# A change to a kernel

A Trainium2 kernel in raw Bass. Each change is traced through the code before it is run; then its result is given, and at the end why.

## The inputs

From the reference program:

~~~python
kernel_name = 'mk_decoder_preln_d4_seqx_r4_38baa7'
~~~

The reference program's inputs, by name, type and shape:

~~~text
x: float32 [16, 128, 256]
ctx_768: float32 [16, 128, 192]
L0_attn_Wq: float32 [256, 256]
L0_attn_bq: float32 [256]
L0_attn_Wk: float32 [256, 256]
L0_attn_bk: float32 [256]
L0_attn_Wv: float32 [256, 256]
L0_attn_bv: float32 [256]
L0_attn_Wo: float32 [256, 256]
L0_attn_bo: float32 [256]
L0_xattn_Wq: float32 [256, 256]
L0_xattn_bq: float32 [256]
L0_xattn_Wk: float32 [192, 256]
L0_xattn_bk: float32 [256]
L0_xattn_Wv: float32 [192, 256]
L0_xattn_bv: float32 [256]
L0_xattn_Wo: float32 [256, 256]
L0_xattn_bo: float32 [256]
L0_xattn_ln_gamma: float32 [256]
L0_xattn_ln_beta: float32 [256]
L0_ffn_Wr: float32 [256, 32]
L0_ffn_br: float32 [32]
L0_ffn_Wg_s: float32 [256, 128]
L0_ffn_bg_s: float32 [128]
L0_ffn_Wu_s: float32 [256, 128]
L0_ffn_bu_s: float32 [128]
L0_ffn_Wd_s: float32 [128, 256]
L0_ffn_bd_s: float32 [256]
L0_ffn_Wg: float32 [32, 256, 128]
L0_ffn_bg: float32 [32, 128]
L0_ffn_Wu: float32 [32, 256, 128]
L0_ffn_bu: float32 [32, 128]
L0_ffn_Wd: float32 [32, 128, 256]
L0_ffn_bd: float32 [32, 256]
L1_attn_W_q: float32 [256, 256]
L1_attn_W_k: float32 [256, 256]
L1_attn_W_v: float32 [256, 256]
L1_attn_W_o: float32 [256, 256]
L1_attn_centers: float32 [16, 64, 16]
L1_attn_log_scales: float32 [16, 64]
L1_attn_amplitudes: float32 [16, 64]
L1_xattn_Wq: float32 [256, 1024]
L1_xattn_Wk: float32 [192, 1024]
L1_xattn_Wv: float32 [192, 1024]
L1_xattn_Wo: float32 [1024, 256]
L1_xattn_bo: float32 [256]
L1_ffn_w_gate: float32 [1024, 256]
L1_ffn_w_up: float32 [1024, 256]
L1_ffn_w_down: float32 [256, 1024]
L2_attn_norm_w: float32 [256]
L2_attn_out_w_blk: float32 [256, 512]
L2_attn_out_b_blk: float32 [256]
L2_attn_f_in_w: float32 [1288, 256]
L2_attn_f_conv_w: float32 [768, 4]
L2_attn_f_conv_b: float32 [768]
L2_attn_f_dt_bias: float32 [8]
L2_attn_f_A_log: float32 [8]
L2_attn_f_D: float32 [8]
L2_attn_f_gnorm_w: float32 [512]
L2_attn_f_out_w: float32 [256, 512]
L2_attn_b_in_w: float32 [1288, 256]
L2_attn_b_conv_w: float32 [768, 4]
L2_attn_b_conv_b: float32 [768]
L2_attn_b_dt_bias: float32 [8]
L2_attn_b_A_log: float32 [8]
L2_attn_b_D: float32 [8]
L2_attn_b_gnorm_w: float32 [512]
L2_attn_b_out_w: float32 [256, 512]
L2_xattn_Wq: float32 [256, 512]
L2_xattn_Wk: float32 [192, 512]
L2_xattn_Wv: float32 [192, 512]
L2_xattn_Wout: float32 [512, 256]
L2_xattn_bout: float32 [256]
L2_ffn_Wg: float32 [256, 8]
L2_ffn_W1: float32 [8, 256, 512]
L2_ffn_W2: float32 [8, 512, 256]
L3_attn_proj_w: float32 [256, 256]
L3_attn_proj_b: float32 [256]
L3_attn_wq: float32 [16, 16, 16]
L3_attn_wk: float32 [16, 16, 16]
L3_xattn_Wq: float32 [256, 512]
L3_xattn_Wk: float32 [192, 512]
L3_xattn_Wv: float32 [192, 512]
L3_xattn_Wo: float32 [512, 256]
L3_xattn_bo: float32 [256]
L3_ffn_W_fc: float32 [1024, 256]
L3_ffn_b_fc: float32 [1024]
L3_ffn_A_fc: float32 [16, 256]
L3_ffn_B_fc: float32 [1024, 16]
L3_ffn_W_proj: float32 [256, 1024]
L3_ffn_b_proj: float32 [256]
L3_ffn_A_proj: float32 [16, 1024]
L3_ffn_B_proj: float32 [256, 16]
~~~

## The kernel

This version passes the check below. Parts that the changes do not touch are left out, as marked.

~~~python
from contextlib import ExitStack, contextmanager
import itertools
from itertools import count
import numpy as np
import concourse.bass as bass
from concourse import mybir
F32 = mybir.dt.float32
BF16 = mybir.dt.bfloat16
F32R = mybir.dt.float32r
I32 = mybir.dt.int32
ALU = mybir.AluOpType
ACT = mybir.ActivationFunctionType
# ... lines 13 to 17 left out
GROUP = 4
# ... lines 19 to 28 left out
class Core:
    def __init__(self, nc, w):
        self.nc, self.w = nc, w
        self.turn = self.count = self.names = self.due = 0
        self.side, self.coming, self.issued, self.mine = "left", [], [0, 0], 1
@contextmanager
def phase(k, title, signals):
    nc = k.nc
    mine, other = k.banks[k.turn], k.banks[1 - k.turn]
    k.turn = 1 - k.turn
# ... lines 39 to 117 left out
def land_part(k, late=()):
    part = Part("land", "late")
    @part.sync
    def _(sp, s):
        for dst, src in late:
            sp.dma_start(dst, src).then_inc(s["late"], 16)
        if late:
            sp.wait_ge(s["late"], 16 * len(late))
# ... lines 126 to 225 left out
        last = nc.vector.bn_stats(k.stats[:, j, :], source(j))
    link(last)
    for j in range(GROUP):
        last = nc.vector.bn_aggr(k.moments[:, j, :], k.stats[:, j, :])
# ... lines 230 to 235 left out
def norm_part(k, g, dst, banks=(0, 1), all_tokens=None):
    nc = k.nc
    part = Part("norm", "step measured rooted normed turned")
# ... lines 239 to 306 left out
def l0_attn(k):
    nc = k.nc
    n = "L0_attn_"
    HEADS = 4
    with ExitStack() as stack:
# ... lines 312 to 360 left out
        for s_ in slots:
            here = list(jobs_of(s_))
            g_, step_ = norm_of(s_)
            if step_ is not None and step_ >= 2:
                here.append(("x", g_, step_ - 2))
# ... lines 366 to 369 left out
        names = ("sided scored step peaked exped summed scaled turned copied mixed taken projected added biased made act_took dve_took "
                 "measured rooted normed")
        with phase(k, "attention", names) as (block, s_):
# ... lines 373 to 381 left out
            def _(pe):
# ... lines 383 to 414 left out
                def turn(b, r):
                    pe.wait_ge(s_["scaled"], 4 * b + r + 1)
                    if 4 * b + r >= 2:
                        pe.wait_ge(s_["copied"], 4 * b + r - 1)
                    for i in range(HEADS):
                        last = nc.tensor.transpose(turned_bank(r)[:, sl(i)], attn_w[:, b % 2, r, i, :], k.ident[:, :])
                    last.then_inc(s_["turned"], 1)
# ... lines 422 to 439 left out
                for s in slots:
# ... lines 441 to 444 left out
                    if here:
                        turn(s, 0)
                        turn(s, 1)
# ... lines 448 to 453 left out
                    if here:
                        turn(s, 2)
                        turn(s, 3)
# ... lines 457 to 464 left out
            def _(dve):
# ... lines 466 to 495 left out
                def add(b):
                    dve.wait_ge(s_["projected"], b + 1)
                    dve.wait_ge(s_["biased"], b // GROUP + 1)
# ... lines 499 to 590 left out
            def _(pool):
                def bias(g):
                    x = k.x[:, sl(g, GROUP), :]
                    nc.gpsimd.tensor_tensor(x, x, bo[:, :].unsqueeze(1).broadcast_to([P, GROUP, DIM]), ALU.add).then_inc(s_["biased"], 1)
# ... lines 595 to 607 left out
def cross_attention(k, layer, heads, wo_name, bo_name, kept=None, ternary_ahead=False):
    nc = k.nc
    W = heads * 64
# ... lines 611 to 614 left out
    with ExitStack() as stack:
# ... lines 616 to 641 left out
        def is_unit(n):
            return 0 <= n < UNITS
# ... lines 644 to 657 left out
        def norm_in(s):
            half, step = (s + 9) // GROUP, (s + 9) % GROUP
            return (half // PB, step) if half % PB == 0 and half // PB < GROUPS and half // PB > 2 // (PB + 1) else (None, None)
# ... lines 661 to 666 left out
        names = ("scored read step exped summed scaled turned copied mixed taken query_made query_took double_made "
                 "first_took second_took projected added measured rooted normed xturned x_took biased ")
        names += "keys_in0 keys_in1 values_in0 values_in1 wo_in" if kept is not None else "sized spread spread_read"
        SIZED, SPREAD, ROUNDING = (10, 12), 16, range(18, 30, 2)
        with phase(k, "cross", names) as (block, s_):
# ... lines 672 to 687 left out
            def _(pe):
# ... lines 689 to 748 left out
                def turn(n):
                    for side in range(2):
                        pe.wait_ge(s_["scaled"], 2 * n + side + 1)
                        if n >= 1:
                            pe.wait_ge(s_["copied"], 2 * n - 1 + side)
                        for i in range(4):
                            last = nc.tensor.transpose(turned_bank(side)[:, sl(i)], attn_w[:, n % 2, side, i, :], k.ident[:, :])
                        last.then_inc(s_["turned"], 1)
# ... lines 757 to 810 left out
                for s in slots:
                    if is_unit(s + 1):
                        score(s + 1)
                    if is_unit(s):
                        turn(s)
# ... lines 816 to 821 left out
                    g, step = norm_in(s)
                    if g is not None and step >= 2:
                        turn_x(g, step - 2)
                    if is_unit(s - 1):
                        project(s - 1)
                    if is_unit(s):
                        mix(s)
            @block.vector
            def _(dve):
# ... lines 831 to 877 left out
                def add(n):
                    half, g, p, j = place(n)
                    dve.wait_ge(s_["projected"], n + 1)
                    dve.wait_ge(s_["biased"], g + 1)
# ... lines 882 to 891 left out
                for s in slots:
                    if is_unit(s + 1):
# ... lines 894 to 897 left out
                    if is_unit(s + 1):
                        for side in range(2):
                            sum_up(s + 1, side)
                    g, step = norm_in(s)
# ... lines 902 to 905 left out
                    if is_unit(s - 1):
# ... lines 907 to 910 left out
            def _(act):
# ... lines 912 to 953 left out
                for s in slots:
                    if is_unit(s - 1):
                        take(s - 1)
                    if is_unit(s):
                        for side in range(2):
                            copy(s, side)
                    if is_unit(s + 1):
# ... lines 961 to 963 left out
                    if is_unit(s + 1):
# ... lines 965 to 967 left out
                    g, step = norm_in(s)
# ... lines 969 to 973 left out
            def _(pool):
                def bias(g):
                    pool.wait_ge(s_["normed"], GROUP * (g + 1))
                    x = k.x[:, sl(g, GROUP), :]
                    nc.gpsimd.tensor_tensor(x, x, bo[:, :].unsqueeze(1).broadcast_to([P, GROUP, DIM]), ALU.add).then_inc(s_["biased"], 1)
# ... lines 979 to 986 left out
                for s in slots:
                    if is_unit(s + 1):
                        for side in range(2):
                            scale(s + 1, side)
                    g, step = norm_in(s)
# ... lines 992 to 1053 left out
def empty_phase(k):
    with phase(k, "turn", "none") as (block, s):
        pass
def l0_xattn(k):
    nc = k.nc
    n = "L0_xattn_"
    HEADS = 4
    LENGTHS, OUTER, INNER = slice(0, 2 * GROUP), slice(2 * GROUP, 3 * GROUP), slice(3 * GROUP, 4 * GROUP)
    with ExitStack() as stack:
# ... lines 1063 to 1099 left out
        def jobs_of(s):
            g, jj = group_of(s), step_of(s)
            first, second, late = (), (), []
            if in_group(g):
# ... lines 1104 to 1107 left out
                else:
                    first, second = ("k", g, 0), ("k", g, 1)
                    late += [("q", g, 0), ("q", g, 1)]
            if jj < 2 and in_group(g + 1):
                late.append(("x", g + 1, jj))
            return first, second, late
# ... lines 1114 to 1132 left out
        names = ("loaded step scored peaked exped summed scaled turned copied mixed taken projected yed made act_took dve_took "
                 "squared rooted inverted normed united k_united resided pool_step outer_normed outered cleared expert")
        with phase(k, "attention", names) as (block, s_):
# ... lines 1136 to 1144 left out
            def _(pe):
# ... lines 1146 to 1193 left out
                def turn(b, r):
                    pe.wait_ge(s_["scaled"], 4 * b + r + 1)
                    if 4 * b + r >= 2:
                        pe.wait_ge(s_["copied"], 4 * b + r - 1)
                    for i in range(HEADS):
                        last = nc.tensor.transpose(turned_bank(r)[:, sl(i)], attn_w[:, b % 2, r, i, :], k.ident[:, :])
                    last.then_inc(s_["turned"], 1)
# ... lines 1201 to 1218 left out
                for s in slots:
                    first, second, late = jobs_of(s)
# ... lines 1221 to 1224 left out
                    if here:
                        turn(s, 0)
                        turn(s, 1)
# ... lines 1228 to 1235 left out
                    if here:
                        turn(s, 2)
                        turn(s, 3)
# ... lines 1239 to 1245 left out
                    for job in late:
# ... lines 1247 to 1250 left out
            def _(dve):
# ... lines 1252 to 1360 left out
                for s in slots:
                    first, second, late = jobs_of(s)
# ... lines 1363 to 1393 left out
                    for job in late:
# ... lines 1395 to 1407 left out
            def _(act):
# ... lines 1409 to 1435 left out
                for s in slots:
                    first, second, late = jobs_of(s)
# ... lines 1438 to 1453 left out
                    for job in late:
# ... lines 1455 to 1465 left out
            def _(pool):
                g_ = nc.gpsimd
                link = Link(pool, s_["pool_step"])
                def unite(s, g):
# ... lines 1470 to 1472 left out
                    g_.tensor_tensor(unit[:, :, 0, :], qk[:, :, 0, :], inverse[:, 0:2 * GROUP:2].unsqueeze(2).broadcast_to([P, GROUP, DIM]),
                                     ALU.mult).then_inc(s_["united"], 1)
                def reside(g):
                    if g >= 2:
                        pool.wait_ge(s_["yed"], GROUP * (g - 1))
                    g_.tensor_tensor(resid[g % 2][:, :, :], qk[:, :, 0, :], bo[:, :].unsqueeze(1).broadcast_to([P, GROUP, DIM]),
                                     ALU.add).then_inc(s_["resided"], 1)
                def outer(g, part):
                    whole = y[g % 2][:, :, :]
                    if part == 0:
                        pool.wait_ge(s_["outer_normed"], GROUP * (g + 1))
                        link(g_.tensor_tensor(whole, whole, gamma[:, :].unsqueeze(1).broadcast_to([P, GROUP, DIM]), ALU.mult))
                    elif part == 1:
                        link(g_.tensor_tensor(whole, whole, beta[:, :].unsqueeze(1).broadcast_to([P, GROUP, DIM]), ALU.add))
                    else:
                        x = k.x[:, sl(g, GROUP), :]
                        g_.tensor_tensor(x, x, whole, ALU.add).then_inc(s_["outered"], 1)
# ... lines 1490 to 1496 left out
                for half in range(2):
                    g_.memset(v[half][:, :, :, :, :], 0.0).then_inc(s_["cleared"], 1)
                all_loaded(pool)
                for kept, source in zip(k.last_y[1:], (gamma, beta)):
                    g_.tensor_copy(kept[:, :, :].rearrange("p a b -> p (a b)"), source[:, :])
                for s in slots:
                    for b, half in ((s, 1), (s + 1, 0)):
                        if 0 <= b < BATCH:
                            pool.wait_ge(s_["summed"], 2 * b + half + 1)
                            for r in (2 * half, 2 * half + 1):
                                w = attn_w[:, b % 2, r, :, :]
                                g_.tensor_tensor(w, w, share[:, b % 2, r, :].unsqueeze(2).broadcast_to([P, HEADS, P]),
# ... lines 1509 to 1515 left out
def l0_ffn(k):
# ... lines 1517 to 1531 left out
    with ExitStack() as stack:
# ... lines 1533 to 1536 left out
        before = sb(k, stack, "before", [P, P])
# ... lines 1538 to 1557 left out
        which, which_now = sb(k, stack, "which", [P, 8, TOP], mybir.dt.uint32), sb(k, stack, "which_now", [P, 8 * TOP])
# ... lines 1559 to 1625 left out
        with phase(k, "experts", names) as (block, s), ExitStack() as more:
# ... lines 1627 to 1687 left out
            def _(pe):
# ... lines 1689 to 1731 left out
                def turn(m):
                    if m == 0:
                        for job in (("choose", 2), ("own", 1)):
                            job_taken(pe, job)
                    if m % BATCHED == 0:
                        count = min(BATCHED, ALL - m)
                        if m <= BEGIN[2] < m + count:
                            job_taken(pe, ("own", 2))
                        _, values = nc.values_load_multi_w_load_instructions(
                            owner[0:1, m:m + count], engines=[mybir.EngineType.PE], min_val=0, max_val=E - 1,
                            skip_runtime_bounds_check_because="the owners are clamped to the last expert")
                        expert_of.update({m + j: value for j, value in enumerate(values)})
                    pe.wait_ge(s[f"read{m % 4}"], 16 * (m // 4 + 1))
                    if m >= 2:
                        pe.wait_ge(s["tile_copied"], m - 1)
                    for kt in range(KD):
                        last = nc.tensor.transpose(turned_bank(m)[:, sl(kt)], tile_in[:, m % 4, sl(kt)], k.ident[:, :])
                    last.then_inc(s["tile_turned"], 1)
                def up(u):
# ... lines 1751 to 1779 left out
                for u in range(-3, UNITS):
# ... lines 1781 to 1783 left out
                    if is_tile(u + 3):
                        turn(u + 3)
                    if 0 <= u + 2 < UNITS:
                        up(u + 2)
# ... lines 1788 to 1838 left out
            def _(dve):
                v = nc.vector
                link = Link(dve, s["step"])
                def norm():
                    tiles = range(GROUP, BATCH)
                    dve.wait_ge(s["outered"], 1)
                    both = slice(tiles[0], tiles[-1] + 1)
                    for t in tiles:
                        last = v.bn_stats(stats[:, t, :], k.x[:, t, :])
                    link(last)
                    for t in tiles:
                        last = v.bn_aggr(moments[:, t, :], stats[:, t, :])
                    link(last)
                    link(v.tensor_scalar(rstd[:, both], moments[:, both, 1], LN_EPS, None, ALU.add))
                    v.reciprocal(rstd[:, both], rstd[:, both]).then_inc(s["measured"], 1)
                    dve.wait_ge(s["rooted"], 1)
                    for t in tiles:
                        v.tensor_scalar(rows[:, t, :], k.x[:, t, :], moments[:, t, 0:1], rstd[:, t:t + 1], ALU.subtract, ALU.mult).then_inc(s["normed"], 1)
# ... lines 1857 to 1976 left out
                norm()
                for _ in routing(1):
                    pass
                late = routing(2)
                for u in range(-3, UNITS):
# ... lines 1982 to 1987 left out
                    if u in LATE_PIECES:
                        next(late, None)
# ... lines 1990 to 1994 left out
def l2_ffn(k):
# ... lines 1996 to 2005 left out
    with ExitStack() as stack:
# ... lines 2007 to 2009 left out
        same, earlier, before, inner, order = (sb(k, stack, m, [P, P]) for m in ("same", "earlier", "before", "inner", "order"))
# ... lines 2011 to 2065 left out
        with phase(k, "route", names) as (block, s), ExitStack() as more:
# ... lines 2067 to 2093 left out
            def _(pe):
# ... lines 2095 to 2139 left out
                def turn(i):
                    pe.wait_ge(s[f"read{i % 4}"], 16 * (i // 4 + 1))
                    if i >= 2:
                        pe.wait_ge(s["tile_copied"], i - 1)
                    for kt in range(KD):
                        last = nc.tensor.transpose(turned_bank(i)[:, sl(kt)], tile_in[:, i % 4, sl(kt)], k.ident[:, :])
                    last.then_inc(s["tile_turned"], 1)
                def weight(i, at, width):
                    return experts[:, bass.ds(expert_of[i], 1), at:at + width].rearrange("p o d -> p (o d)")
                def up(i):
# ... lines 2150 to 2170 left out
                for i in range(-3, TILES):
                    if i + 3 < TILES:
                        turn(i + 3)
                    if 0 <= i + 2 < TILES:
                        up(i + 2)
# ... lines 2176 to 2217 left out
                    v.tensor_scalar(rows[:, t, :], k.x[:, t, :], moments[:, t, 0:1], rstd[:, t:t + 1], ALU.subtract, ALU.mult).then_inc(s["normed"], 1)
# ... lines 2219 to 2295 left out
def l3_ffn(k):
# ... lines 2297 to 2305 left out
    with ExitStack() as stack:
# ... lines 2307 to 2335 left out
        with phase(k, "feed", names) as (block, s):
# ... lines 2337 to 2345 left out
            def _(pe):
# ... lines 2347 to 2352 left out
                def turn(g):
                    if g >= 1:
                        pe.wait_ge(s["high"], 2 * g - 1)
                        pe.wait_ge(s["low"], 2 * g - 1)
                    for j in range(GROUP):
                        pe.wait_ge(s["normed"], g * GROUP + j + 1)
                        for kt in range(KD):
                            last = nc.tensor.transpose(k.ps[:, TURN[kt], sl(j)], k.normed[:, j, sl(kt)], k.ident[:, :])
                    last.then_inc(s["xturned"], 1)
# ... lines 2362 to 2377 left out
                def up(at):
# ... lines 2379 to 2424 left out
                turn(0)
                sense(0)
                for at in range(STEPS + LAG):
                    if at < STEPS:
                        up(at)
                    if at in TURNS:
                        turn(TURNS.index(at) + 1)
# ... lines 2432 to 2596 left out
            def _(pool):
                link = Link(pool, s["readied"])
                g_ = nc.gpsimd
                landed(k, pool)
                link(g_.memset(inward[:, :, :].bitcast(F32), 0.0))
                link(g_.tensor_copy(inward[:, :, 0:DEEP], raw_a[:, :, :]))
                for kt in range(KD):
                    low = inward[:, kt, 0:DEEP].rearrange("p (a two r) -> p a two r", two=2, r=RANK)[:, :, 1, :]
                    g_.tensor_tensor(low, raw_a[:, kt, :].rearrange("p (a two r) -> p a two r", two=2, r=RANK)[:, :, 1, :], low.bitcast(F32),
                                     ALU.subtract).then_inc(s["readied"], 1)
                for at in range(STEPS):
                    pool.wait_ge(s["gelu_done"], 2 * at + 2)
                    g_.tensor_tensor(h_parts[1][:, at % BLOCKS, :], h[:, at % RING, :], h_parts[0][:, at % BLOCKS, :].bitcast(F32),
                                     ALU.subtract).then_inc(s["h_low"], 1)
def l1_attn(k):
# ... lines 2612 to 2617 left out
    with ExitStack() as stack:
# ... lines 2619 to 2641 left out
        def slot_work(g):
# ... lines 2643 to 2651 left out
            for j in range(GROUP + 1):
# ... lines 2653 to 2656 left out
                if here and j >= 1:
                    work.append(("turn", g, j - 1))
# ... lines 2659 to 2675 left out
        with phase(k, "affinity", names) as (block, s):
# ... lines 2677 to 2691 left out
            def _(pe):
# ... lines 2693 to 2724 left out
                def make(job):
# ... lines 2726 to 2760 left out
                    elif kind == "turn":
# ... lines 2762 to 2772 left out
                    else:
                        if kind == "sum" and i == 0:
                            round_done(pe, "capped", ("round", "q", g, T - 1))
                            job_taken(pe, ("turn", g, GROUP - 1))
# ... lines 2777 to 2794 left out
            def _(act):
# ... lines 2796 to 2807 left out
                def take(job):
# ... lines 2809 to 2812 left out
                    elif kind == "pool":
                        if i >= 2:
                            job_made(act, ("turn", g, i - 2))
                        elif g:
                            job_made(act, ("turn", g - 1, i + 2))
# ... lines 2818 to 2841 left out
            def _(dve):
                v = nc.vector
                link = Link(dve, s["step"])
                def prepare():
# ... lines 2846 to 2861 left out
                    norm(1)
# ... lines 2863 to 2897 left out
                def norm(g):
                    dve.wait_ge(s["rooted"], g + 1)
                    if g:
                        job_made(dve, ("x", g - 1, KD - 1))
                    for j in range(GROUP):
                        last = v.tensor_scalar(k.normed[:, j, :], row(g, j), k.moments[:, j, 0:1], k.rstd[:, j:j + 1], ALU.subtract, ALU.mult)
                    last.then_inc(s["normed"], 1)
                def take(job):
# ... lines 2906 to 2913 left out
                    elif kind == "turn":
# ... lines 2915 to 2954 left out
                for g in SLOTS:
                    later = g + 2 if g + 2 in (0, 2, 3) else None
                    steps = [] if later is None else [norm, measure]
# ... lines 2958 to 2995 left out
def l1_ffn(k):
# ... lines 2997 to 3004 left out
    with ExitStack() as stack:
# ... lines 3006 to 3053 left out
        with phase(k, "ternary", names) as (block, s):
# ... lines 3055 to 3188 left out
            def _(dve):
# ... lines 3190 to 3213 left out
                def norm(g):
                    dve.wait_ge(s["rooted"], g + 1)
                    for j in range(GROUP):
                        last = v.tensor_scalar(k.normed[:, j, :], row(g, j), k.moments[:, j, 0:1], k.rstd[:, j:j + 1], ALU.subtract, ALU.mult)
                    link(last)
                    inverses(k.normed[:, :, :])
                    for j in range(GROUP):
                        last = v.tensor_scalar(k.normed[:, j, :], k.normed[:, j, :], inverse[:, j:j + 1], MAGIC, ALU.mult, ALU.add)
                    link(last)
                    if g:
                        job_made(dve, ("x", g - 1))
                    for i in range(2):
                        link(v.tensor_scalar(factor[g % 2][:, i, :], peak[:, :], 1.0 / 127.0, size[:, i, 1:2], ALU.mult, ALU.mult))
                        if i == 0:
                            v.tensor_scalar(rounded_x[:, :, :], k.normed[:, :, :], MAGIC, 127.0, ALU.subtract, ALU.min).then_inc(s["rounded_x"], 1)
# ... lines 3229 to 3255 left out
                norm(0)
                for slot in range(GROUPS + 1):
                    if slot < GROUPS:
# ... lines 3259 to 3264 left out
                        if slot + 1 < GROUPS:
                            norm(slot + 1)
# ... lines 3267 to 3285 left out
def l2_attn(k):
    nc = k.nc
    INNER, STATE, HEADS, WIDTH, TAPS = 512, 128, 8, 64, 4
# ... lines 3289 to 3297 left out
    with ExitStack() as stack:
# ... lines 3299 to 3306 left out
        rate, dt_bias, out_b = (sb(k, stack, m, [P, w]) for m, w in (("rate", 2 * HEADS), ("dt_bias", 2 * HEADS), ("out_b", DIM)))
        loads += a + [(rate[:, :], k.w[n + "A"]), (dt_bias[:, :], k.w[n + "dt_bias"]), (out_b[:, :], k.w[n + "out_b"])]
# ... lines 3309 to 3387 left out
        normed = sb(k, stack, "normed", [P, GROUP, DIM])
        conved = [sb(k, stack, "conved", [P, CH, GT]) for _ in range(2)]
        gate = [sb(k, stack, "gate", [P, M, GT]) for _ in range(2)]
        raw, dt, decay, e, up, miss, late, total, minus, left = (sb(k, stack, m, [P, 2, GROUP, HEADS]) for m in (
            "raw", "dt", "decay", "e", "up", "miss", "late", "total", "minus", "left"))
# ... lines 3393 to 3401 left out
        def is_unit(u):
            return 0 <= u < UNITS
        def way(u):
            return ways[u % 2]
        def norm_in(u):
            return u // 2 + 1 if u % 2 == 0 and u // 2 + 1 < GROUPS else None
        def rates_in(u):
            return (u + 1) // 2 if u % 2 and (u + 1) // 2 < GROUPS else None
        names = ("measured rooted normed turned_x took_x biased raw sized exped_e plussed logged decayed summed split turned_thirds "
                 "took_thirds entered started tapped conved gated paired took_pairs turned took_inputs spread exped step")
        with phase(k, "scan", names) as (block, s):
# ... lines 3413 to 3417 left out
            def _(pe):
# ... lines 3419 to 3427 left out
                def make_raw(g):
                    need(pe, "took_x", KD * (g + 1))
                    for j in range(GROUP):
                        for kt in range(KD):
                            last = nc.tensor.matmul(k.ps[:, 7, sl(j, 2 * HEADS)], k.xT[:, kt, sl(j)], dt_w[:, kt, :],
                                                    start=kt == 0, stop=kt == KD - 1)
                    last.then_inc(s["raw"], 1)
# ... lines 3435 to 3446 left out
                def enter(u, i):
                    if not is_unit(u):
# ... lines 3449 to 3489 left out
                def turn(u, j):
                    bank = pair_bank(u, 1 + j)
                    for m in range(M):
                        last = nc.tensor.transpose(bank[:, sl(m)], conved[u % 2][:, m, sl(j)], k.ident[:, :])
                    last.then_inc(s["turned"], 1)
# ... lines 3495 to 3523 left out
                                                k.ones[:, 0:1], start=True, stop=True)
                    last.then_inc(s["square_sums"], 1)
                def leave(u, j):
                    if j >= 2:
                        need(pe, "added", GROUP * u + j - 1)
                    elif is_unit(u + 1):
                        need(pe, "exped", HEADS * (u + 1) + 7 + j)
                    else:
                        need(pe, "added", GROUP * (u - 1) + 3 + j)
                    if j == 0:
                        need(pe, "multiplied", M * (u + 1))
                    for m in range(M):
# ... lines 3536 to 3549 stand in the diff
                        if i == 5 and is_unit(u - 1):
                            square_sums(u - 1)
                    for i in range(M):
                        if is_unit(u):
                            mix(u, i)
                        enter(u + 1, CH + i)
                        if is_unit(u - 1):
                            leave(u - 1, i)
                        if i == 1 and rates_in(u) is not None:
                            sum_decays(rates_in(u))
                    if rates_in(u) is not None:
                        turn_thirds(rates_in(u))
                    if norm_in(u) is not None:
                        turn_x(norm_in(u))
            @block.scalar
            def _(act):
# ... lines 3566 to 3570 left out
                def log_rates(g):
                    act.wait_ge(s["plussed"], g + 1)
                    nc.scalar.activation(up[:, :, :, :], up[:, :, :, :], ACT.Ln).then_inc(s["logged"], 1)
# ... lines 3574 to 3608 left out
                for u in range(-2, UNITS + 1):
                    if rates_in(u) is not None:
                        raise_rates(rates_in(u))
                    if is_unit(u):
                        take_pairs(u)
                    for h in range(HEADS):
                        if is_unit(u + 1) and h < FIRST:
                            kind, m = ORDER[h]
                            (start if kind == "channel" else copy_gate)(u + 1, m)
                        if is_unit(u):
                            raise_head(u, h)
                    if rates_in(u) is not None:
                        log_rates(rates_in(u))
                    if is_unit(u - 1):
                        act.wait_ge(s["meant"], u)
                        nc.scalar.activation(scale[(u - 1) % 2][:, :], scale[(u - 1) % 2][:, :], ACT.Sqrt).then_inc(s["scaled"], 1)
                    g = norm_in(u)
# ... lines 3626 to 3628 left out
                    if is_unit(u + 1):
# ... lines 3630 to 3639 left out
                    if rates_in(u) is not None:
                        act.wait_ge(s["turned_thirds"], rates_in(u) + 1)
                        nc.scalar.activation(thirdsT[:, :], k.ps[0:6 * HEADS, 7, 256:512].bitcast(BF16), ACT.Copy).then_inc(s["took_thirds"], 1)
                    if g is not None:
                        for kt in range(KD):
                            act.wait_ge(s["turned_x"], KD * g + kt + 1)
                            nc.scalar.activation(k.xT[:, kt, :], k.ps[:, kt, :], ACT.Copy, scale=norm_w[:, kt:kt + 1]).then_inc(s["took_x"], 1)
                        for kt in range(KD):
                            nc.scalar.activation(x_parts[0][:, kt, :], k.ps[:, kt, :], ACT.Copy, scale=norm_w[:, kt:kt + 1]).then_inc(s["high_x"], 1)
            @block.gpsimd
            def _(pool):
                g_ = nc.gpsimd
                for u in range(-2, UNITS + 1):
                    if is_unit(u):
                        for h in range(HEADS):
                            if h == 0:
# ... lines 3656 to 3671 stand in the diff
                            pool.wait_ge(s["gated"], M * u + m + 1)
                            g_.tensor_tensor(y[u % 2][:, m, :], y[u % 2][:, m, :], gate[u % 2][:, m, :], ALU.mult).then_inc(s["multiplied"], 1)
                            if m == 0:
                                need(pool, "square_sums", u)
                            pool.wait_ge(s["multiplied"], M * u + m + 1)
                            if m >= 2:
                                pool.wait_ge(s["squared"], SQUARINGS * u + 2 * m - 1)
                            g_.tensor_tensor(squares[:, min(m, 1), :], y[u % 2][:, m, :], y[u % 2][:, m, :], ALU.mult).then_inc(s["squared"], 1)
# ... lines 3680 to 3685 stand in the diff
                link = Link(dve, s["step"])
                def take_inputs(u, j):
                    dve.wait_ge(s["turned"], GROUP * u + j + 1)
                    if j == 0:
                        need(dve, "mixed", M * u)
                    bank = k.ps[:, 5 + (9 * u + 1 + j) % 2, :].rearrange("p (h d) -> p h d", d=WIDTH)
                    v.tensor_tensor(inputs[:, j, :].rearrange("p (h d) -> p h d", d=WIDTH), bank,
                                    dt[:, u % 2, j, :].unsqueeze(2).broadcast_to([P, HEADS, WIDTH]), ALU.mult).then_inc(s["took_inputs"], 1)
                def tap(u, m):
                    dve.wait_ge(s["started"], CH * u + m + 1)
                    source = k.ps[:, 2 + (JOBS * u + ORDER.index(("channel", m))) % 3, :].rearrange("p (j t) -> p j t", j=GROUP)
                    out = conved[u % 2][:, m, :].rearrange("p (j t) -> p j t", j=GROUP)
# ... lines 3698 to 3705 left out
                    last.then_inc(s["tapped"], 1)
                def measure(g):
                    tiles = slice(GROUP * g, GROUP * g + GROUP)
                    for j in range(GROUP):
                        last = v.bn_stats(k.stats[:, j, :], k.x[:, GROUP * g + j, :])
                    link(last)
                    for j in range(GROUP):
                        last = v.bn_aggr(k.moments[:, j, :], k.stats[:, j, :])
                    link(last)
                    link(v.tensor_scalar(roots[:, 0, :], k.moments[:, :, 1], LN_EPS, None, ALU.add))
                    link(v.reciprocal(roots[:, 0, :], roots[:, 0, :]))
# ... lines 3717 to 3729 stand in the diff
                        last = v.tensor_scalar(normed[:, j, :], k.normed[:, j, :], roots[:, 1, j:j + 1], None, ALU.mult)
                    last.then_inc(s["normed"], 1)
                def low_x(g):
                    dve.wait_ge(s["high_x"], KD * (g + 1))
                    v.tensor_tensor(x_parts[1][:, :, :], k.xT[:, :, :], x_parts[0][:, :, :].bitcast(F32), ALU.subtract).then_inc(s["low_x"], 1)
                def take_raw(g):
                    dve.wait_ge(s["raw"], g + 1)
                    v.tensor_tensor(raw[:, :, :, :].rearrange("p d j h -> p j d h"),
                                    k.ps[:, 7, 0:64].rearrange("p (j d h) -> p j d h", j=GROUP, d=2),
                                    dt_bias[:, :].rearrange("p (d h) -> p d h", d=2).unsqueeze(1).broadcast_to([P, GROUP, 2, HEADS]),
                                    ALU.add).then_inc(s["took_raw"], 1)
                def all_of(t):
                    return t[:, :, :, :].rearrange("p d j h -> p (d j h)")
                def plus_one(g):
                    dve.wait_ge(s["exped_e"], g + 1)
                    v.tensor_scalar(all_of(up), all_of(e), 1.0, None, ALU.add).then_inc(s["plussed"], 1)
                    dve.wait_ge(s["plussed"], g + 1)
                    link(v.tensor_scalar(all_of(late), all_of(up), 1.0, None, ALU.subtract))
                    link(v.tensor_scalar(all_of(miss), all_of(late), 0.0, None, ALU.is_equal))
                    link(v.tensor_tensor(all_of(late), all_of(late), all_of(miss), ALU.add))
                    link(v.reciprocal(all_of(late), all_of(late)))
                    v.tensor_tensor(all_of(late), all_of(late), all_of(e), ALU.mult)
                    link(v.tensor_tensor(all_of(miss), all_of(miss), all_of(e), ALU.mult))
                def decays(g):
                    dve.wait_ge(s["logged"], g + 1)
                    link(v.tensor_tensor(all_of(up), all_of(up), all_of(late), ALU.mult))
                    link(v.tensor_tensor(all_of(up), all_of(up), all_of(miss), ALU.add))
                    link(v.scalar_tensor_tensor(all_of(dt), all_of(raw), 0.0, all_of(up), ALU.max, ALU.add))
                    v.tensor_tensor(decay[:, :, :, :], dt[:, :, :, :], rate[:, :].rearrange("p (d h) -> p d h", d=2).unsqueeze(2)
                                    .broadcast_to([P, 2, GROUP, HEADS]), ALU.mult).then_inc(s["decayed"], 1)
                def split(g):
                    dve.wait_ge(s["summed"], g + 1)
                    need(dve, "exped", HEADS * 2 * g)
                    link(v.tensor_copy(all_of(total), k.ps[:, 7, 64:128]))
                    v.tensor_scalar(all_of(minus), all_of(total), -1.0, None, ALU.mult)
# ... lines 3765 to 3776 left out
                    v.reciprocal(scale[u % 2][:, :], scale[u % 2][:, :]).then_inc(s["meant"], 1)
                def skip(u, m):
                    dve.wait_ge(s["mixed"], M * u + m + 1)
                    v.scalar_tensor_tensor(y[u % 2][:, m, :], conved[u % 2][:, m, :], small[way(u), "D"][:, m:m + 1],
                                           k.ps[:, 5 + (9 * u + 5 + m) % 2, :], ALU.mult, ALU.add).then_inc(s["skipped"], 1)
                def add(u, j):
                    if j == 0:
                        dve.wait_ge(s["scaled"], u + 1)
                        dve.wait_ge(s["biased"], u // 2 + 1)
                    dve.wait_ge(s["left"], GROUP * u + j + 1)
                    x = k.x[:, GROUP * (u // 2) + j, :]
# ... lines 3788 to 3804 stand in the diff
                    if is_unit(u - 1):
                        mean(u - 1)
                    if rates is not None:
                        decays(rates)
                    for i in range(M):
                        if is_unit(u):
                            skip(u, i)
                        if is_unit(u + 1) and i < 2:
# ... lines 3813 to 3820 stand in the diff
    nc = k.nc
    H, D = 16, 16
    QT = TOKENS // P
    PAIRS, TILE = H // 2, P // 2
    Q_PARTS, K_PARTS, PLACES = (0, 0, 1), (0, 1, 0), (0, D, 2 * D + 2)
    DEEP = 3 * D + 2
    VW = D + 1
    CHUNK = 512
    CHUNKS = TOKENS // CHUNK
    n = "L3_attn_"
    parts_dram = nc.dram_tensor("parts", (4 * DIM, TOKENS), F32, kind="Internal").ap()
    zero_rows = nc.dram_tensor("zero_rows", (2 * TOKENS // DIM, DIM), F32, kind="Internal").ap()
    with ExitStack() as stack:
# ... lines 3834 to 3844 left out
        with ExitStack() as inner:
# ... lines 3846 to 3850 left out
            with phase(k, "split", names) as (block, s):
                @block.sync
                def _(sp):
# ... lines 3854 to 3864 left out
                    for turn in range(2):
                        sp.wait_ge(s[f"stored{turn}"], 16 * 2 * 2 * KD * GROUPS // 2)
# ... lines 3867 to 3870 left out
                def _(pe):
                    def turn(g):
                        for j in range(GROUP):
                            pe.wait_ge(s["normed"], g * GROUP + j + 1)
                            if j == 0 and g >= 1:
                                pe.wait_ge(s["x_act"], g)
                                pe.wait_ge(s["x_dve"], g)
                            for kt in range(KD):
                                last = nc.tensor.transpose(k.ps[:, kt, sl(j)], k.normed[:, j, sl(kt)], k.ident[:, :])
                        last.then_inc(s["xturned"], 1)
# ... lines 3881 to 3899 left out
                    turn(0)
                    for g in range(GROUPS):
                        project(g)
                        if g + 1 < GROUPS:
                            turn(g + 1)
# ... lines 3905 to 4021 left out
        names = ("loaded0 loaded1 pool_step cleared fetched probed maxed peaked parted rows_turned raised scored read mixed outed "
                 "unturned summed shared added value_made value_took biased")
        with phase(k, "heads", names) as (block, s):
# ... lines 4025 to 4179 left out
            def _(pool):
                link = Link(pool, s["pool_step"])
                g_ = nc.gpsimd
                done = {"fetched": 0, "parted": 0, "summed": 0, "added": 0}
                def fetch(pair):
# ... lines 4185 to 4188 left out
                    g_.tensor_copy(head_values[:, pair % 2, :, :, 0:VW],
                                   values[:, :, sl(pair, 2), :].rearrange("p t a v -> p a t v")).then_inc(s["fetched"], 1)
                    done["fetched"] += 1
                def part(r):
# ... lines 4193 to 4196 left out
                    link(g_.tensor_copy(out[:, :, :, 0].bitcast(F32R), m))
                    g_.tensor_tensor(out[:, :, :, 1], m, out[:, :, :, 0], ALU.subtract).then_inc(s["parted"], 1)
                    done["parted"] += 1
                def lay_rows(r):
# ... lines 4201 to 4206 left out
                    for a in range(2):
                        row0 = TILE * a + 2 * D
                        rows = queries[pair % 2][row0:row0 + 2, sl(c, CHUNK)].rearrange("p (b q t) -> p b q t", b=4, q=4)
                        for quarter in range(4):
                            g_.tensor_copy(rows[:, :, quarter, :], peak_rows[PAD * quarter:PAD * quarter + 2, r % 2, :, a, :]).then_inc(s["raised"], 1)
                    pool.wait_ge(s["raised"], 8 * (r + 1))
                def add_halves(u):
# ... lines 4214 to 4217 left out
                    g_.tensor_tensor(sums[:, :, :, :], unturned[:, :, 0:2, 0:VW], unturned[:, :, 2:4, 0:VW], ALU.add).then_inc(s["summed"], 1)
                    done["summed"] += 1
                def add(u):
                    pair, c = u // CHUNKS, u % CHUNKS
                    pool.wait_ge(s["shared"], u + 1)
                    g_.tensor_tensor(fresh[:, :, :, :], sums[:, :, :, 0:D], share[:, :, :].unsqueeze(3).broadcast_to([P, 4, 2, D]),
# ... lines 4224 to 4226 left out
                    g_.tensor_tensor(x, x, fresh[:, :, :, :], ALU.add).then_inc(s["added"], 1)
                    done["added"] += 2
                def add_bias(i):
                    pool.wait_ge(s["value_took"], i + 1)
                    whole = values[:, 2 * i:2 * i + 2, :, 0:D]
                    g_.tensor_tensor(whole, whole, bp_all[:, :].rearrange("p (h d) -> p h d", d=D).unsqueeze(1).broadcast_to([P, 2, H, D]),
                                     ALU.add).then_inc(s["biased"], 1)
# ... lines 4234 to 4236 left out
                pool.wait_ge(s["biased"], QT // 2)
                link(g_.memset(peak_parts[:, :, :, :, :], 0.0))
# ... lines 4239 to 4250 left out
def lay_out_rest(i, w):
# ... lines 4252 to 4263 left out
    up, up_s = gate_and_up("W*", 2), gate_and_up("W*_s", 1)
    down = np.concatenate([i[n + "Wd"], i[n + "Wd_s"][None]])
    w[n + "experts"] = np.concatenate([by_partition(np.concatenate([up, up_s[None]]), 2), down], axis=2).transpose(1, 0, 2)
# ... lines 4267 to 4303 left out
    w[n + "norm_w"], w[n + "out_b"] = columns(i[n + "norm_w"]), np.repeat(row(i[n + "out_b_blk"]), P, axis=0)
# ... lines 4305 to 4354 left out
def build(nc, w, out):
    with ExitStack() as stack:
# ... lines 4357 to 4366 left out
        k.scan = {m: stack.enter_context(nc.semaphore(f"scan_{m}")) for m in (
            "high_x low_x gate_read took_raw normed_x pool_step weighted mixed skipped multiplied squared square_sums meant scaled left added".split())}
# ... lines 4369 to 4371 left out
        k.normed = sb(k, stack, "normed", [P, GROUP, DIM])
# ... lines 4373 to 4430 left out
~~~

## The check

Each version is built for the chip and then run in the instruction-level simulator with its race detector on. The run must end, and the outputs must be finite and agree with the reference within bounds. A version can fail by a data race, a semaphore race, a deadlock, NaN or inf, wrong values, a read of memory that it has not written, or a refusal by the build. The simulator fills memory that was never written with NaN and refuses most reads of bytes that still belong to an earlier tile. The race detector takes semaphore waits and drains, with what follows from them, as order. Queue order serves between TensorE's matmuls and transposes, except in the row-tile case below; on another engine it does not order a compute instruction's write after an earlier compute instruction's read, whatever the distance. It also counts as data races, when nothing orders them, two engines on one PSUM bank and 32-partition quadrant, reads included; two matmuls from different row tiles of one tiling mode into one bank and quadrant; and two Pool instructions in which different Q7 cores both read or both write the same 16 partitions, the cores being counted from each operand's start partition. A wait on an engine's compute instruction covers its earlier compute instructions. Most reads of SBUF or PSUM bytes last written under another tensor's name are refused, padding included.

## Change 1, to the kernel above

~~~diff
--- before.py
+++ after.py
@@ -3536,14 +3536,14 @@
                         last = nc.tensor.matmul(k.ps[:, j % 2, 0:DIM], y[u % 2][:, m, sl(j)], folded[way(u)][:, m, :], start=m == 0, stop=m == M - 1)
                     last.then_inc(s["left"], 1)
                 for u in range(-2, UNITS + 1):
-                    if rates_in(u) is not None:
-                        make_raw(rates_in(u))
                     if is_unit(u):
                         pair(u)
                     for i in range(HEADS):
+                        if is_unit(u) and i < GROUP:
+                            turn(u, i)
+                        if i == 0 and rates_in(u) is not None:
+                            make_raw(rates_in(u))
                         if is_unit(u):
-                            if i < GROUP:
-                                turn(u, i)
                             spread(u, i)
                         if i < CH:
                             enter(u + 1, i)
@@ -3656,16 +3656,6 @@
                                 pool.wait_ge(s["took_pairs"], u + 1)
                             pool.wait_ge(s["exped"], HEADS * u + h + 1)
                             g_.tensor_tensor(lasting[:, h, :, :], lasting[:, h, :, :], pairs[:, :, :], ALU.mult).then_inc(s["weighted"], 1)
-                    g = norm_in(u)
-                    if g is not None:
-                        pool.wait_ge(s["normed_x"], g + 1)
-                        for j in range(GROUP):
-                            last = g_.tensor_tensor(k.x[:, GROUP * g + j, :], k.x[:, GROUP * g + j, :], k.normed[:, j, :], ALU.add)
-                        last.then_inc(s["pool_step"], 1)
-                        pool.wait_ge(s["pool_step"], g + 1)
-                        for j in range(GROUP):
-                            last = g_.tensor_tensor(k.x[:, GROUP * g + j, :], k.x[:, GROUP * g + j, :], out_b[:, :], ALU.add)
-                        last.then_inc(s["biased"], 1)
                     if is_unit(u):
                         for m in range(M):
                             pool.wait_ge(s["skipped"], M * u + m + 1)
@@ -3680,6 +3670,16 @@
                             if m >= 1:
                                 pool.wait_ge(s["squared"], SQUARINGS * u + 2 * m)
                                 g_.tensor_tensor(squares[:, 0, :], squares[:, 0, :], squares[:, 1, :], ALU.add).then_inc(s["squared"], 1)
+                    g = norm_in(u)
+                    if g is not None:
+                        pool.wait_ge(s["normed_x"], g + 1)
+                        for j in range(GROUP):
+                            last = g_.tensor_tensor(k.x[:, GROUP * g + j, :], k.x[:, GROUP * g + j, :], k.normed[:, j, :], ALU.add)
+                        last.then_inc(s["pool_step"], 1)
+                        pool.wait_ge(s["pool_step"], g + 1)
+                        for j in range(GROUP):
+                            last = g_.tensor_tensor(k.x[:, GROUP * g + j, :], k.x[:, GROUP * g + j, :], out_b[:, :], ALU.add)
+                        last.then_inc(s["biased"], 1)
             @block.vector
             def _(dve):
                 v = nc.vector
@@ -3717,13 +3717,14 @@
                     link(v.tensor_tensor(roots[:, 1, :], k.moments[:, :, 1], roots[:, 0, :], ALU.mult))
                     link(v.tensor_scalar(roots[:, 1, :], roots[:, 1, :], LN_EPS, None, ALU.add))
                     v.reciprocal(roots[:, 1, :], roots[:, 1, :]).then_inc(s["measured"], 1)
-                def norm(g):
+                def norm_first(g):
                     need(dve, "rooted", g)
                     need(dve, "biased", g)
                     for j in range(GROUP):
                         last = v.tensor_scalar(k.normed[:, j, :], k.x[:, GROUP * g + j, :], k.moments[:, j, 0:1], roots[:, 0, j:j + 1],
                                                ALU.subtract, ALU.mult)
                     last.then_inc(s["normed_x"], 1)
+                def norm_second(g):
                     dve.wait_ge(s["normed_x"], g + 1)
                     need(dve, "turned_x", KD * g)
                     for j in range(GROUP):
@@ -3788,17 +3789,17 @@
                     v.scalar_tensor_tensor(x, k.ps[:, j % 2, 0:DIM], scale[u % 2][:, j:j + 1], x, ALU.mult, ALU.add).then_inc(s["added"], 1)
                 for u in range(-2, UNITS + 1):
                     rates, normed_now = rates_in(u), norm_in(u)
+                    if is_unit(u):
+                        take_inputs(u, 0)
                     if rates is not None:
                         low_x(rates)
                         take_raw(rates)
-                    if is_unit(u):
-                        take_inputs(u, 0)
                     for m in range(CH):
                         if is_unit(u) and m + 1 < GROUP:
                             take_inputs(u, m + 1)
                         if is_unit(u + 1) and m < 4:
                             tap(u + 1, m)
-                        if m == 1 and rates is not None:
+                        if m == 3 and rates is not None:
                             plus_one(rates)
                         if m == 3 and normed_now:
                             measure(normed_now)
@@ -3813,8 +3814,10 @@
                             tap(u + 1, 4 + i)
                         if is_unit(u - 1):
                             add(u - 1, i)
-                        if i == 0 and normed_now is not None:
-                            norm(normed_now)
+                        if i == 2 and normed_now is not None:
+                            norm_first(normed_now)
+                        if i == 3 and normed_now is not None:
+                            norm_second(normed_now)
                         if i == 2 and rates is not None:
                             split(rates)
 def l3_attn(k):
~~~

### Trace

1. Hunks in order.
 - PE: `make_raw(rates_in(u))` moves from ahead of `pair(u)` to i == 0, after `turn(u, 0)` and before `spread(u, 0)`. It touches bank 7, columns 0:64, and `took_x`, `raw`.
 - Pool: the block for `norm_in(u)` leaves its place before the multiply/square loop (removal hunk).
 - Pool: the same block returns after that loop. It touches `k.x`, `k.normed`, `out_b`, `normed_x`, `pool_step`, `biased`.
 - DVE: `norm` is split into `norm_first` (writes `k.normed`) and `norm_second` (writes `normed`).
 - DVE: `take_inputs(u, 0)` now precedes `low_x`/`take_raw`; `plus_one` goes from m == 1 to m == 3.
 - DVE: the norms go from i == 0 to i == 2 and i == 3.

2. Slot numbers. `norm_in` gives u=-2 → g 0, u=0 → 1, u=2 → 2. `rates_in` gives u=-1 → g 0, u=1 → 1, u=3 → 2. The parities differ, so norm and rates never share a slot. With INNER = 512, M is taken as 4, so i == 3 is reached, also at u=-2.

3. Does anything ahead of `make_raw` on PE now need what it makes? At u=-1 there is no pair or turn, so `make_raw(0)` runs at i == 0 before `enter(0, 0)`, as before relative to the enters. At u=1 the order is `pair(1)`, `turn(1, 0)`, `make_raw(1)`, `spread(1, 0)`. DVE opens slot 1 with `take_inputs(1, 0)`, which waits `turned` >= 5 and `mixed` >= M; `turn(1, 0)` gives the 5 and slot 0's mixes the rest. Then `take_raw` waits `raw` >= 2, which PE issues next. Had DVE kept `take_raw` first, that would still be no cycle unless `turn(1, 0)` needed a later DVE step; the new order on both sides agrees.

4. Does `turn(1, 0)` need ACT's slot 1? Banks alternate by `5 + (9u + job) % 2`. The pair is job 0, and turn 0 is job 1, in the other bank. The earlier user of that bank is mix 3 of unit 0, read by `skip(0, 3)` in DVE's slot 0. `turn(1, 1)` returns to the pair's bank and needs `take_pairs(1)`, behind `raise_rates(1)` on ACT; that needs at most `took_raw`, which follows `make_raw` at i == 0, ahead of `turn(1, 1)`. The chain goes forward only. The bodies of `pair`, `pair_bank` and `raise_rates` are left out.

5. Could bank 7 collide? The PSUM page makes any two engines in one bank and quadrant a collision, disjoint columns included. `make_raw` writes later than it did, with PE's earlier waits still ahead of it, so older readers (`split`, ACT's `thirdsT` copy) stay ordered. `take_raw` reads later, so the next PE write into bank 7 matters. `sum_decays` and `turn_thirds` come behind `decayed`, a later DVE instruction. `square_sums(u - 1)` at i == 5 has its bank in left-out lines. Even if it were 7, `turn(u, 3)` reuses the bank of `turn(u, 1)`, whose reader `take_inputs(u, 1)` is issued after `take_raw`; waiting for that reader covers `take_raw`. Spread's output is in banks 0 and 1, as `leave`'s `exped` waits suggest.

6. `low_x` writes `x_parts[1]` under `wait_ge(s["high_x"], KD * (g + 1))`. Moving it later keeps that wait. `enter(u + 1, ...)` takes the new parts in slot u; whether it waits on `low_x` is in left-out lines, but PE reaches it without being required by `take_inputs(u, 0)`: `turn(u, 0)` precedes `enter(u + 1, 0)`. No cycle there.

7. `plus_one` at m == 3 is the serious question: ACT's `log_rates` waits `plussed`, and DVE now runs `tap(u + 1, 2)` and `tap(u + 1, 3)` first, each waiting on `started`. If channel 2 or 3 is started after `log_rates`, ACT and DVE block each other. FIRST and ORDER are left out. ACT, however, does `act.wait_ge(s["meant"], u)` before the later block under `if is_unit(u + 1)`, and DVE's `mean(u - 1)` follows all four taps of its first loop. The passing program in a middle slot, u=2, therefore already requires channels 0 to 3 to be started in the head loop. The head loop contains `start`, `copy_gate` and `raise_head`; none of those needs `plussed`, since the rates being raised serve group g, units 2g and 2g+1, after slot u. That closes it. At u=-1, where `meant` is absent, ORDER and FIRST are the same.

8. Buffers of `plus_one`: `e`, `up`, `late`, `miss`. `e` comes from `exped_e`; `decays` still follows after the first loop. The unlinked multiply into `late` is covered by the link on `miss` after it. `take_inputs` reads `dt`, which `decays` writes later in the slot behind several links. No order is lost.

9. DVE norms, g=1 at u=0. `measure(1)` runs at m == 3 of the first loop; ACT makes `rooted` 1; `norm_first` needs `rooted` 1 and `biased` 1. The latter is Pool's slot -2, so its reads of `k.normed` for group 0 are complete before the overwrite. `norm_second` waits `normed_x` >= 2, the completion of `norm_first`, as the Vector page requires for a same-engine read after write. `normed` is free by `turned_x` >= KD. With g=0 these bounds are 0.

10. Write after read on DVE: `measure(2)` at u=2 rewrites `roots` and `moments` read by the norms at u=0. Between them, at u=1, `take_raw(1)` waits `raw`, which follows `took_x`, `turned_x` and `normed` of group 1. So both norms have finished.

11. Is a cycle made by delaying `normed`? PE consumes it in `turn_x` at the end of the slot, after `mix`, `enter` and `leave`; DVE's skips and adds need only those. ACT's `took_x` comes after. The removed early self-wait at i == 0 was never present in odd slots, so taps and skips cannot rest on it.

12. Pool at u=0: weighted, then multiplies and squares, then waits `normed_x` >= 2. Its loop needs `skipped` 1 to 4, the last from i == 3; neither `skip` nor the norms wait for this slot's `biased`. For g=1 the consumers are `norm_first(2)` in slot 2 and `add(2, 0)` in slot 3, both with `biased` >= 2, well after. `add(u - 1)` at u=2 writes group 0 while Pool updates group 2: separate `k.x` rows. `norm_first` has read `x` before Pool writes it, by `normed_x`. Pool's second addition waits `pool_step`. At the last norm slot, g = GROUPS - 1, the same distances hold; beyond it the block is skipped. PE's `leave` needs `multiplied`, which now comes sooner.

13. Increment counts are unchanged and each semaphore keeps one producing engine, so no wait gains a second way to be met. No operand changes shape, engine or memory.

14. Weighing: no fault was found. The riskiest move is `plus_one` behind taps 2 and 3, closed by ACT's `meant` wait ahead of the later starts; the riskiest access is the later `take_raw` read of bank 7, closed by the turns that wait for later DVE reads. What remains is in unseen bodies. The forecast is a pass.

Verdict before the run: it passes the check (chance of passing: 86 in 100).

### Result

The version failed with a data race.

~~~text
RaceCondition: Single-core race (core 0)
WRITE(up_242) without proper synchronization with prior op READ(up_242) which is DVE instruction #2579, but this WRITE is only synchronized with DVE instructions through #2578.
Prior Instruction I-28985 : DVE TensorScalarPtr wait:S[scan10_plussed]>=1 out=[dt.float32@late_244_set:[[64, 128], [1, 64]]] in=[dt.float32@up_242_set:[[64, 128], [1, 64]], 1] op0=AluOpType.subtract reverse0=False op1=AluOpType.bypass reverse1=False apply_transpose=False is_tensor_scalar_addr=False is_scalar_tensor_tensor=False is_tensor_tensor_scan=False negate_second_output=False  update:S[scan10_step]++1
Current Instruction I-27732 : ACT Activation wait:S[scan10_plussed]>=1 out=[dt.float32@up_242_set:[[64, 128], [1, 64]]] in=[dt.float32@up_242_set:[[64, 128], [1, 64]], 0, 1, 0] func=ActivationFunctionType.Ln  update:S[scan10_logged]++1
~~~

## Trying a fix

The message sets ACT's in-place `ACT.Ln` on `up` (I-27732) against DVE's `late = up - 1.0` (I-28985, DVE #2579). ACT is ordered only through #2578, the `e + 1.0` that raises `plussed`. Both instructions wait for `plussed` >= 1, so this is group 0 at u=-1, and nothing makes the logarithm follow the subtraction's read. `plus_one` at m == 1 had taps 2 and 3 behind it; ACT's head loop likely waited for one of them. The move to m == 3 took that cover away. A repair that keeps both accesses to `up` must signal ACT after the read. The subtraction is the only reader of `up` left in `plus_one`, so it should raise `plussed`, while `link` orders the addition before it. This keeps `plus_one` at m == 3.

~~~diff
--- before.py
+++ after.py
@@ -3744,7 +3744,7 @@
                 def plus_one(g):
                     dve.wait_ge(s["exped_e"], g + 1)
-                    v.tensor_scalar(all_of(up), all_of(e), 1.0, None, ALU.add).then_inc(s["plussed"], 1)
+                    link(v.tensor_scalar(all_of(up), all_of(e), 1.0, None, ALU.add))
+                    v.tensor_scalar(all_of(late), all_of(up), 1.0, None, ALU.subtract).then_inc(s["plussed"], 1)
                     dve.wait_ge(s["plussed"], g + 1)
-                    link(v.tensor_scalar(all_of(late), all_of(up), 1.0, None, ALU.subtract))
                     link(v.tensor_scalar(all_of(miss), all_of(late), 0.0, None, ALU.is_equal))
                     link(v.tensor_tensor(all_of(late), all_of(late), all_of(miss), ALU.add))
~~~

ACT's wait for `plussed` now covers both the write of `up` and the subtraction that reads it, so the logarithm may overwrite it. DVE still waits between the addition, the subtraction and the test on `late`. `plussed` still rises once per group, and the number of links is unchanged. ACT needs one further DVE instruction that depends on nothing from ACT, so no cycle arises. The remaining risk is another order that the move removed in left-out lines. Chance of passing: 85 in 100.

The patched version passed the check.

The pass confirms that raising `plussed` at the subtract closes the race with `plus_one` still at m == 3; the patched version was not run on a chip. This is a cure: it gives up only the overlap of `ACT.Ln` with the subtract, which was the fault. The forecast's "depends on nothing from ACT" is too wide: the linked add still follows the wait on `exped_e`, likely ACT's. The earlier cover by taps is a guess at left-out lines.

## Why change 1 failed

The check's rule decides: only waits, drains and what follows from them order engines, and a wait on a compute instruction covers that instruction and its engine's earlier compute instructions, not the next one. The passing kernel has the same early signal. Its likely protection: the taps read banks rotating by `% 3`, so a refill waits for `tapped`, and ACT's later `start` or `copy_gate` for the refill; `enter` and `start` are left out. The Trainium skill's architecture page calls unsynchronised access to one memory a real hazard, so a chip could compute `late` from the logarithm.

The trace in hindsight. Step 8 went wrong. It listed `e`, `up`, `late`, `miss`, looked at DVE's own order and at `decays`, and ended "No order is lost". It never set ACT's in-place `nc.scalar.activation(up[:, :, :, :], up[:, :, :, :], ACT.Ln)` against the subtract that reads `up`. Yet step 7 had just written "ACT's `log_rates` waits `plussed`", and used it only to look for a deadlock.

The printed `plus_one` shows the increment on the add, with the read of `up` one instruction later. That sends the search to whatever DVE work after the subtract ACT had waited for, and the diff moves the call behind taps 2 and 3, the very work that could supply it.

Step 13's remark that increment counts are unchanged was true but beside the point: the count stayed, while what followed the increment moved. Step 14 accordingly ranked the wrong access as riskiest. Step 7's finding of no deadlock held: the patched version keeps `plus_one` behind the taps and ran to its end. Two slips changed nothing: at g=0 `norm_second` waits for `normed_x` >= 1, not 0 (step 9), and `add` also waits for `scaled` and `biased` (step 11).

To carry over. When a call moves on its engine, check each semaphore it raises for accesses to the announced buffer issued after the increment. If the waiting engine overwrites that buffer, or reads what such an access writes, some other wait must cover the access: find the instruction which that wait counts and see whether it still comes after the access.
